# A change to a kernel

A Trainium2 kernel in raw Bass. Each change is traced through the code before it is run; then its result is given, and at the end why.

## The inputs

The reference program's inputs, by name, type and shape:

~~~text
x: float32 [12500, 32]
src: int32 [400000]
dst: int32 [400000]
edge_attr_16: float32 [400000, 16]
edge_attr_32: float32 [400000, 32]
L0_gnn_w1a: float32 [48, 96]
L0_gnn_b1a: float32 [96]
L0_gnn_w1b: float32 [96, 96]
L0_gnn_b1b: float32 [96]
L0_gnn_w2a: float32 [128, 48]
L0_gnn_b2a: float32 [48]
L0_gnn_w2b: float32 [48, 32]
L0_gnn_b2b: float32 [32]
L1_gnn_eps: float32 [1]
~~~

## The kernel

This version passes the check below. Parts that the changes do not touch are left out, as marked.

~~~python
from collections import namedtuple
from contextlib import ExitStack
import concourse.bass as bass
from concourse import mybir
P = 128
WINDOW = 48
WINDOW_SHARE_BITS = 16
WINDOW_SHARE = -(-(1 << WINDOW_SHARE_BITS) // WINDOW)
TILES = 5
CHUNK = TILES * P
SLOTS = 5
ROW_PAD = SLOTS
# ... lines 13 to 30 left out
BATCH_SLOTS = ((0, 1), (2, 3), (4,))
# ... lines 32 to 35 left out
def odd(turn):
    return turn.offset % 2
# ... lines 38 to 42 left out
def spread(ap, count, axis):
    shape = list(ap.shape)
    shape.insert(axis, count)
    return ap.unsqueeze(axis).broadcast_to(shape)
def since(homes, n):
    count = len(homes)
    for back in range(1, count + 1):
        if homes[(n - back) % count] == homes[n]:
            return back
def gnn_kernel(nc, x, src_cols, src_picks, dst_cols, dst_rows, edge16, edge32, w1a, b1a, w1b_t, b1b,
               w2a, b2a, w2b, b2b, eps, out):
    N, D = x.shape
    EDGE_ROWS = edge16.shape[1]
    D_EDGE = EDGE_ROWS // TILES
    PICK_ROW = P - D
    CHUNKS = edge16.shape[0]
    H1 = b1a.shape[0]
    H2 = b2a.shape[0]
    NP = 125
    BLOCKS = N // NP
    ITERS = CHUNKS // SLOTS
    SUMS = H1 + 1
    H2C = H2 + 1
    R_PAD = 64
    PSUM_COLS = 512
    LN_BLOCKS = 20
    LN_STEPS = BLOCKS // LN_BLOCKS
    GROUP = P // D
    GROUPS = BLOCKS // GROUP
    STEP_GROUPS = LN_BLOCKS // GROUP
# ... lines 73 to 82 left out
    PLACES = ITERS * PICK_ROWS
    SUM_COLS = max(N + 2 * WINDOW, P * BLOCKS)
    WIDES = 3
# ... lines 86 to 91 stand in the diff
    assert PITCH * D <= PSUM_COLS and EDGE_ROWS < PICK_ROW and PIECE <= PITCH == BLOCKS - (PIECES - 1) * PIECE
    assert all(block * PIECE_SHARE >> PIECE_SHARE_BITS == block // PIECE for block in range(BLOCKS))
    assert all(end % BATCH == 0 for end in LATE_ENDS) and LATE_ENDS[-1] == BLOCKS and PAIRS * NP <= PSUM_COLS and BATCHES % OUT_PARTS == 0 and BATCH * P <= PSUM_COLS
    projected_rows = nc.dram_tensor("projected_rows", [N, H1], F32, kind="Internal").ap()
    hidden_rows = nc.dram_tensor("hidden_rows", [N, D], F32, kind="Internal").ap()
# ... lines 97 to 100 left out
    with ExitStack() as ctx:
        def sb(name, shape, dt=F32, scope=None):
            return (scope or ctx).enter_context(nc.sbuf_tensor(name, shape, dt))
        def sem(name):
            return ctx.enter_context(nc.semaphore(name))
# ... lines 106 to 111 left out
        w_edge = sb("w_edge", [P, TILES, H1])
# ... lines 113 to 146 left out
        def slots_of(parity):
            return slice(parity * SLOTS, (parity + 1) * SLOTS)
        def edge_r(k, parity):
            return edges[:, parity * SLOTS + k, :].rearrange("p (t d) -> p t d", d=D)
        def edge_t(k, parity):
            return edges[:, parity * SLOTS + k, 0:P]
        gathered = [sb(f"gathered{k}", [P, TILES, H1]) for k in range(SLOTS)]
        messages = sb("messages", [P, SLOTS * TILES, SUMS])
# ... lines 155 to 161 stand in the diff
        opened = sem("opened")
        ramps_ready = sem("ramps_ready")
        destinations_in = sem("destinations_in")
# ... lines 165 to 184 left out
        assert SCRATCH <= SUM_COLS
# ... lines 186 to 194 left out
        def move_rows(engine, to, of, done):
            for rows in SPLIT_ROWS:
                engine.dma_start(to(rows), of(rows)).then_inc(done, 16)
        ROWS_MOVED = 16 * len(SPLIT_ROWS)
        def rows_of_batch(picks, b):
            rows = [pick.row for pick in picks if pick.slot in BATCH_SLOTS[b]]
# ... lines 201 to 212 left out
        def centre(dve, step, s, blocks_of=ln_blocks):
# ... lines 214 to 221 left out
        def add_squares(dve, squares, step, s, blocks_of=ln_blocks):
# ... lines 223 to 226 left out
        def scale(dve, step, s, blocks_of=ln_blocks):
# ... lines 228 to 235 left out
        def square(act, squares, step, s, blocks_of=ln_blocks):
# ... lines 237 to 240 left out
        def root(act, step, s, blocks_of=ln_blocks):
# ... lines 242 to 268 left out
        def subtract_high(engine, blocks, high, p):
            for j, of_piece, of_step in segments(blocks):
                whole_blocks = slice(blocks.start + of_step.start, blocks.start + of_step.stop)
# ... lines 272 to 274 left out
        def copy_high(blocks, high, p):
            for j, of_piece, of_step in segments(blocks):
                last = nc.scalar.copy(piece_of(part_high, j)[:, :, of_piece].rearrange("p f b -> p b f"),
# ... lines 278 to 282 left out
        def gathered_rows(k, row):
            flat = gathered[k][:, :, :].rearrange("p t n -> p (t n)")[:, 0:TILES * row]
            return flat.rearrange("p (t n) -> p t n", n=row)
# ... lines 286 to 291 left out
        def prepare(scope):
            squares, masked = [borrowed_steps(sums[:, 0:SCRATCH_EDGES], s) for s in range(2)], borrowed_steps(
                sums[:, 0:SCRATCH_EDGES], 2)
# ... lines 295 to 300 stand in the diff
            sources_in = sem("sources_in")
            diagonals_in = sem("diagonals_in")
            diagonals_clear = sem("diagonals_clear")
# ... lines 304 to 312 left out
            turned_copied = sem("turned_copied")
# ... lines 314 to 321 left out
            codes_ready = sem("codes_ready")
            places_ready = sem("places_ready")
            codes_turned = sem("codes_turned")
# ... lines 325 to 330 stand in the diff
            def by_scalar(g):
                step, n = divmod(g, STEP_GROUPS)
                return n in (1, 3) if step < CODE_STEP else n < STEP_GROUPS - 1
# ... lines 334 to 336 left out
            def copy_projected(copy, on, g, done):
# ... lines 338 to 340 left out
                copy(projected[0:NP, g % ROW_SLOTS, :, :],
                     bank[2 + g % 2][0:NP, 0:GROUP * H1].rearrange("p (j n) -> p j n", n=H1)).then_inc(done, 1)
            with nc.Block() as block:
                @block.sync
                def _(sp):
                    def load_nodes(step):
                        move_rows(sp, lambda rows: nodes[rows, ln_blocks(step), :],
                                  lambda rows: x_view[rows, ln_blocks(step), :], x_in[step])
# ... lines 349 to 351 left out
                    for j in range(GROUP):
                        sp.dma_start(w_msg[j * D:(j + 1) * D, j, :], w1a[0:D, :]).then_inc(diagonals_in, 16)
# ... lines 354 to 356 left out
                    sp.dma_start(w1b_ext_t[0:H1, 0:H1], w1b_t).then_inc(mean_weights_in, 16)
                    sp.dma_start(w1b_ext_t[0:H1, H1:SUMS], b1b.unsqueeze(1)).then_inc(mean_weights_in, 16)
                    sp.dma_start(w2a_low[0:H1, :], w2a[D:D + H1, :]).then_inc(mean_weights_in, 16)
                    sp.dma_start(sources[:, :, :], src_cols).then_inc(sources_in, 16)
                    for g in range(GROUPS):
                        done, count = moved(g)
                        sp.wait_ge(done, count)
                        move_rows(sp, lambda rows: projected_view[rows, g * GROUP:(g + 1) * GROUP, :],
                                  lambda rows: projected[rows, g % ROW_SLOTS, :, :], rows_out[g % ROW_SLOTS])
                        if g % STEP_GROUPS == 2:
                            k = g // STEP_GROUPS
                            move_rows(sp, lambda rows: by_iter[rows, k, :], lambda rows: dst_rows[rows, k, :], rows_in)
                        if g == TURN_CODES_AFTER + 1:
                            sp.wait_ge(codes_copied, 2)
                            move_rows(sp, lambda rows: owner_rows[rows, :, :], lambda rows: owner_in[rows, :, :],
# ... lines 372 to 375 left out
                def _(act):
                    def copy_turned(g):
# ... lines 378 to 380 left out
                        nc.scalar.copy(hidden_t[:, g % 2, 0:NP], bank[g % 2][:, 0:NP]).then_inc(turned_copied, 1)
                    def copy_self(g):
                        act.wait_ge(self_products, g + 1)
# ... lines 384 to 394 stand in the diff
                    for step in range(LEAD):
                        square(act, squares[step % 2], step, norm)
                    for step in range(LEAD):
                        root(act, step, norm)
                    for step in range(LN_STEPS):
                        ahead = step + LEAD
                        for n, g in enumerate(groups_of(step)):
# ... lines 402 to 404 left out
                            if g and by_scalar(g - 1):
                                copy_projected(nc.scalar.copy, act, g - 1, moved_by_scalar)
# ... lines 407 to 412 left out
                            if g == TURN_CODES_AFTER:
                                act.wait_ge(codes_turned, 2)
                                nc.scalar.copy(owner_in[0:ITERS, 0:FIRST_CODES, :].rearrange("p r e -> p (r e)"),
                                               bank[6][0:ITERS, 0:FIRST_CODES * P]).then_inc(codes_copied, 1)
                                nc.scalar.copy(owner_in[0:ITERS, FIRST_CODES:PICK_ROWS, :].rearrange("p r e -> p (r e)"),
                                               bank[7][0:ITERS, 0:(PICK_ROWS - FIRST_CODES) * P]
# ... lines 419 to 426 left out
                def _(pool):
                    nc.gpsimd.memset(w_msg[:, :, :], 0.0).then_inc(diagonals_clear, 1)
                    nc.gpsimd.memset(w_self[:, :, :], 0.0).then_inc(diagonals_clear, 1)
                    nc.gpsimd.memset(w_out[:, :, :], 0.0).then_inc(diagonals_clear, 1)
                    nc.gpsimd.memset(w_edge[:, :, :], 0.0).then_inc(diagonals_clear, 1)
# ... lines 432 to 444 left out
                    nc.gpsimd.memset(w_mean[H1:SUMS, H2:H2C], 1.0).then_inc(tail_fills, 1)
                    pool.wait_ge(tail_fills, 1)
                    nc.gpsimd.memset(sums[:, SCRATCH:SUM_COLS], 0.0).then_inc(tail_fills, 1)
                    for k in range(SLOTS):
                        nc.gpsimd.memset(message[k][:, :, H1:SUMS], 1.0).then_inc(tail_fills, 1)
# ... lines 450 to 454 left out
                def _(pe):
                    pe.wait_ge(ident_ready, 1)
                    def turn(g):
                        pe.wait_ge(normed, g * GROUP // LN_BLOCKS + 1)
                        if g >= 2:
                            pe.wait_ge(turned_copied, g - 1)
                        nc.tensor.transpose(bank[g % 2][:, 0:NP],
                                            hidden[0:NP, g * GROUP:(g + 1) * GROUP, :].rearrange("p b f -> p (b f)"),
                                            ident[0:NP, 0:NP]).then_inc(turned, 1)
                    turn(0)
                    for g in range(GROUPS):
                        if g + 1 < GROUPS:
# ... lines 467 to 478 stand in the diff
                        nc.tensor.matmul(bank[4 + g % 2][0:NP, 0:GROUP * H2], hidden_t[:, g % 2, 0:NP],
                                         w_self[:, :, :].rearrange("p j n -> p (j n)"), start=True,
                                         stop=True).then_inc(self_products, 1)
                        if g == TURN_CODES_AFTER - 1:
                            pe.wait_ge(codes_ready, 1)
                            for pick in sorted(PICK_TABLE, key=lambda pick: pick.row):
                                first = pick.row < FIRST_CODES
                                to = bank[6] if first else bank[7]
                                column = (pick.row if first else pick.row - FIRST_CODES) * P
                                turn_codes = nc.tensor.transpose(to[0:ITERS, column:column + P],
                                                                 codes[:, :, pick.place], ident[:, :])
                                if pick.row in (FIRST_CODES - 1, PICK_ROWS - 1):
                                    turn_codes.then_inc(codes_turned, 1)
                @block.vector
                def _(dve):
# ... lines 494 to 527 left out
                                                       ).then_inc(codes_ready, 1)
                    def place():
                        nc.vector.scalar_tensor_tensor(out=places[:, :, :].rearrange("p i r -> p (i r)"),
# ... lines 531 to 536 stand in the diff
                    nc.vector.tensor_copy(window_f[:, :], window_i[:, :])
                    nc.vector.tensor_scalar(minus_piece[:, :], piece_i[:, :], -1.0, None, ALU.mult)
                    for step in range(LEAD):
# ... lines 540 to 572 left out
        def sum_near_windows(layer, scope):
            width, row, table = (SUMS, H1, projected_rows) if layer == 0 else (2 * D, D, hidden_rows)
            edge_in = sem(f"edge_in{layer}")
            gather_in = gathers_in[layer]
            multiplied = sem("multiplied") if layer == 0 else None
            added = sem(f"added{layer}")
            indexed = sem(f"indexed{layer}")
            laid_out = sem(f"laid_out{layer}")
            rectified = sem(f"rectified{layer}")
# ... lines 582 to 585 left out
            PICKS = [len(some) for some in picks]
            ROUND = sum(PICKS)
# ... lines 588 to 630 left out
            def owners_of(turn):
                return owner_homes[odd(turn) if layer else 0]
            def wait_for_owners(act, turn):
                if layer == 0:
                    act.wait_ge(owners_in[0][0], 16 * number(turn) + 16)
                else:
                    act.wait_ge(owners_in[1][odd(turn)], 16 * (turn.half + turn.offset // 2) + 16)
            placed_halves = placed_flat.rearrange("p (s f b) -> p s f b", s=2, f=D)
            placed_rows = [placed_halves[:, half, :, :] for half in range(2)]
            def batch_hot(b, parity):
                first = PIECES * P * sum(pick.slot < BATCH_SLOTS[b][0] for pick in picks[1])
                rows = rows_of_batch(picks[parity], b)
                return owner_hot[0:NP, first:first + PIECES * P * (rows.stop - rows.start)]
            def pick_hot(pick, j, parity):
                b = BATCH_OF_SLOT[pick.slot]
                hots = batch_hot(b, parity).rearrange("p (j s e) -> p j s e", j=PIECES, e=P)
                return hots[:, j, pick.row - rows_of_batch(picks[parity], b).start, :]
# ... lines 648 to 659 stand in the diff
            def window_home(k, turn):
                return window_banks[(odd(turn) + k) % 2]
            placed_home = [n % 2 for n in range(ROUND)]
            ramp = {home: bank[home][:, PSUM_COLS - WINDOW:PSUM_COLS] for home in window_banks}
            GEN_STEP = (0, 1, 3) if layer == 0 else (0, 2, 4)
            piece_order = [PIECES - 1, *range(PIECES - 1)]
            products_of_a_pick = [(j, part) for j in piece_order for part in (part_high, part_low)]
            def picks_of(k, turn):
                return [n for n, pick in enumerate(picks[odd(turn)]) if pick.slot == k]
            def tiles_in(k, parity):
                return TILES - sum(pick.slot == k for pick in picks[parity])
            def picks_before(turn):
                return before(turn, *PICKS)
            def place_in_round(n, turn):
                return n + (PICKS[0] if odd(turn) else 0)
            def out_blocks(part):
                return slice(part * BLOCKS // OUT_PARTS, (part + 1) * BLOCKS // OUT_PARTS)
            def picks_ahead(k, turn):
                if layer == 0:
                    return sum(pick.slot < k - 1 for pick in picks[odd(turn)]) - (k == 0)
                return sum(pick.slot < k for pick in picks[odd(turn)])
# ... lines 681 to 684 left out
            with nc.Block(no_gpsimd_drain=True) as block:
                @block.sync
                def _(sp):
# ... lines 688 to 711 left out
                    if layer == 0:
# ... lines 713 to 716 left out
                        for j in range(2):
                            sp.dma_start(w_out[j * R_PAD:j * R_PAD + H2, j, :], w2b).then_inc(late_weights_in, 16)
                            sp.dma_start(w_out[j * R_PAD + H2:j * R_PAD + H2C, j, :],
                                         b2b.unsqueeze(0)).then_inc(late_weights_in, 16)
# ... lines 721 to 740 left out
                def _(pool):
                    def gathers(k, turn, first=False):
                        i = number(turn)
                        pool.wait_ge(rectified, SLOTS * i + (k + 1))
                        if not first:
                            pool.wait_ge(indexed, i)
                            pool.wait_ge(pieces_summed, picks_before(turn) + (ROUND + picks_ahead(k, turn)))
                        pool.sem_inc(opened, 1)
                        for t in range(tiles_in(k, odd(turn))):
# ... lines 750 to 752 left out
                            pool.indirect_dma_start(
                                gathered_rows(k, row)[:, t, :], None, table,
                                bass.IndirectOffsetOnAxis(ap=index(k, odd(turn))[:, t:t + 1], axis=0)
# ... lines 756 to 758 left out
                    with pool.Fori(0, HALVES) as half:
                        for offset in (1, 2):
                            for k in range(SLOTS):
                                gathers(k, Turn(half, offset))
                @block.tensor
                def _(pe):
                    def sum_pieces(n, turn):
                        pick, home = picks[odd(turn)][n], place_in_round(n, turn)
                        pe.wait_ge(owners_hot[BATCH_OF_SLOT[pick.slot]], number(turn) + 1)
                        pe.wait_ge(pieces_placed, picks_before(turn) + (n + ROUND + 1 - since(pick_home, home)))
                        for m, (j, part) in enumerate(products_of_a_pick):
                            rows = piece_of(part, j)
                            last = nc.tensor.matmul(
                                bank[pick_home[home]][:, 0:PITCH * D].rearrange(
                                    "p (f b) -> p f b", b=PITCH)[:, :, 0:rows.shape[2]],
                                pick_hot(pick, j, odd(turn)), rows,
                                start=(m == 0), stop=(m == len(products_of_a_pick) - 1))
                            if m == len(products_of_a_pick) // 2 - 1:
                                last.then_inc(halves_summed, 1)
                        last.then_inc(pieces_summed, 1)
# ... lines 779 to 793 stand in the diff
                        pe.wait_ge(rectified, SLOTS * i + (k + SLOTS + 1))
                        pe.wait_ge(hot, SLOTS * i + (k + 1))
                        pe.wait_ge(summed, SLOTS * i + (k + SLOTS + 1 - len(window_banks)))
                        for t in range(TILES):
                            last = nc.tensor.matmul(bank[window_home(k, turn)][0:summands, 0:WINDOW],
# ... lines 799 to 801 left out
                    def chunks(turn, first=False, last=False):
                        for k in range(SLOTS):
                            if not (last and k + LOOK >= SLOTS):
                                later, slot = at(turn, k + LOOK)
                                for n in picks_of(slot, later):
                                    sum_pieces(n, later)
                            if layer == 0 and not (last and k + 1 >= SLOTS):
                                later, slot = at(turn, k + 1)
                                edge_products(slot, later)
                            if layer == 0 and not (last and k + 2 >= SLOTS):
                                later, slot = at(turn, k + 2)
                                for n in picks_of(slot, later):
                                    turn_pick(n, later)
                            if not (first and k == 0):
                                earlier, slot = at(turn, k - 1)
# ... lines 817 to 819 left out
                    pe.sem_inc(pieces_summed, ROUND)
                    if layer == 0:
                        pe.sem_inc(multiplied, SLOTS)
                        pe.sem_inc(picks_turned, ROUND)
# ... lines 824 to 842 left out
                    if layer:
                        pe.wait_ge(summed, SLOTS * ITERS + SLOTS)
                        for q in range(BATCHES):
                            if q >= len(bank):
                                pe.wait_ge(joined, q - len(bank) + 1)
                            for j in range(BATCH):
                                last = nc.tensor.transpose(bank[q % len(bank)][0:NP, j * P:(j + 1) * P],
# ... lines 850 to 852 left out
                def _(act):
                    def make_hots(b, turn):
# ... lines 855 to 857 left out
                        act.wait_ge(pieces_summed, picks_before(past) + (ROUND + used[-1] + 1))
                        whole_batch = batch_hot(b, odd(turn))
                        hots = whole_batch.rearrange("p (j e) -> p j e", j=PIECES)
                        rows = owners_of(turn)[0:NP, rows_of_batch(picks[odd(turn)], b), :].rearrange("p r e -> p (r e)")
                        for j in range(PIECES):
                            last = nc.scalar.activation(hots[:, j, :], rows, ACT.Square,
# ... lines 864 to 866 left out
                        nc.scalar.activation(whole_batch, whole_batch.bitcast(F32), ACT.Relu, bias=1.0,
                                             scale=-1.0).then_inc(owners_hot[b], 1)
                    def copy_pick(n, turn):
# ... lines 870 to 876 stand in the diff
                        act.wait_ge(windows, SLOTS * i + (k + 1))
                        if layer:
                            act.wait_ge(rows_split, SLOTS * i + (k + 1))
                            nc.scalar.activation(message_parts[:, k, :, 0:2 * D], message[k][:, :, 0:2 * D],
                                                 ACT.Relu).then_inc(rectified, 1)
                        else:
                            act.wait_ge(added, SLOTS * i + (k + SLOTS + 1))
# ... lines 884 to 890 stand in the diff
                        i, slots = number(turn), slots_of(odd(turn))
                        if layer == 0:
                            act.dma_start(edges[0:EDGE_ROWS, slots, 0:P],
# ... lines 894 to 899 left out
                    def chunks(turn, last=False):
                        for k in range(SLOTS):
# ... lines 902 to 904 left out
                            if layer == 0 and not (last and k + 2 >= SLOTS):
                                later, slot = at(turn, k + 2)
                                for n in picks_of(slot, later):
# ... lines 908 to 912 left out
                    act.sem_inc(rectified, SLOTS)
                    if layer == 0:
                        act.sem_inc(picks_copied, ROUND)
# ... lines 916 to 934 left out
                def _(dve):
# ... lines 936 to 956 left out
                    def find_offsets():
                        dve.wait_ge(bounds_in, 48)
                        dve.wait_ge(destinations_in, 16)
                        nc.vector.tensor_tensor(offsets, destinations[:, :, :],
                                                spread(base_all[:, :], TILES, 2), ALU.subtract).then_inc(offset_ready, 1)
# ... lines 962 to 970 left out
                    def select(n, turn):
                        pick, place = picks[odd(turn)][n], place_in_round(n, turn)
                        placed = placed_rows[placed_home[place]]
                        done = picks_before(turn)
                        dve.wait_ge(pieces_summed, done + (n + ROUND + 1))
                        dve.wait_ge(picked, done + (n + ROUND + 1 - since(placed_home, place)))
                        dve.wait_ge(laid_out, 2 * number(turn) + 2)
                        nc.vector.scalar_tensor_tensor(
                            out=placed[:, :, :], in0=spread(window_f[:, 0:PITCH], D, 1),
                            scalar=places_now[:, odd(turn), pick.place:pick.place + 1],
                            in1=bank[pick_home[place]][:, 0:PITCH * D].rearrange("p (f b) -> p f b", f=D),
                            op0=ALU.is_equal, op1=ALU.mult).then_inc(pieces_placed, 1)
                        dve.wait_ge(pieces_placed, done + (n + ROUND + 1))
                        if layer == 0:
                            dve.wait_ge(picks_turned, done + (n + ROUND + 1 - since(wide_home, place)))
                            rows = wide_rows[wide_home[place]][:, PICK_ROW:P]
                        else:
                            dve.wait_ge(rectified, SLOTS * number(turn) + (pick.slot + 1))
                            rows = gathered_rows(pick.slot, row)[:, pick.tile, :]
                        nc.vector.tensor_reduce(rows, placed[:, :, :], AX.X, ALU.add).then_inc(picked, 1)
                    def mark(k, turn):
# ... lines 992 to 994 left out
                        nc.vector.tensor_tensor(
                            onehot[k][:, :, :], spread(ramp[window_home(k, turn)], TILES, 1),
                            spread(offsets_now[:, odd(turn), k, :], WINDOW, 2), ALU.is_equal).then_inc(hot, 1)
                    def add_edges(k, turn):
                        i, counts = number(turn), [16 * tiles_in(k, parity) for parity in range(2)]
# ... lines 1000 to 1013 stand in the diff
                        rows = gathered_rows(k, row)
                        high, low_rest = message[k][:, :, 0:D], message[k][:, :, D:2 * D]
                        dve.wait_ge(added, SLOTS * i + (k + SLOTS + 1))
                        nc.vector.tensor_scalar(high.bitcast(I32), rows.bitcast(I32), HIGH_BITS, HIGH_BITS,
# ... lines 1018 to 1020 left out
                        nc.vector.tensor_tensor(low_rest, rows, high, ALU.subtract).then_inc(rows_split, 1)
# ... lines 1022 to 1024 left out
                    def add_window(k, turn, base):
# ... lines 1026 to 1028 left out
                        nc.vector.tensor_tensor(sums[0:width, bass.ds(base, WINDOW)],
                                                sums[0:width, bass.ds(base, WINDOW)],
                                                bank[window_home(k, turn)][0:width, 0:WINDOW],
                                                ALU.add).then_inc(summed, 1)
                    def lay_out(turn):
                        i, parity = number(turn), odd(turn)
# ... lines 1035 to 1042 left out
                    def chunks(turn, first=False, last=False):
# ... lines 1044 to 1046 left out
                        for k in range(SLOTS):
                            earlier, slot = at(turn, k - 2)
# ... lines 1049 to 1056 left out
                            if not (last and k + SELECT >= SLOTS):
                                later, slot = at(turn, k + SELECT)
                                for n in picks_of(slot, later):
                                    select(n, later)
                    for home in ramp:
                        nc.vector.tensor_copy(ramp[home], window_f[:, :]).then_inc(ramps_ready, 1)
                    dve.sem_inc(added, SLOTS)
                    dve.sem_inc(summed, SLOTS)
                    dve.sem_inc(pieces_placed, ROUND)
                    dve.sem_inc(picked, ROUND)
# ... lines 1067 to 1096 left out
                    def join(q, half, done):
                        b = slice(q * BATCH, (q + 1) * BATCH)
                        turned_rows = bank[q % len(bank)][0:NP, 0:BATCH * P].rearrange("p (b n) -> p b n", n=P)
                        nc.vector.tensor_tensor(nodes[0:NP, b, :], nodes[0:NP, b, :],
                                                turned_rows[:, :, half * D:(half + 1) * D], ALU.add).then_inc(done, 1)
# ... lines 1102 to 1109 left out
        def sum_far_windows(layer):
            width, row, table = (SUMS, H1, projected_rows) if layer == 0 else (D, D, hidden_rows)
# ... lines 1112 to 1116 left out
            added, moved, hot, window = far_added, far_moved, far_hot, far_window
# ... lines 1118 to 1121 left out
            def chunk_messages(i, k):
                chunk = SLOTS * i + k
                with nc.Block() as block:
                    @block.sync
                    def _(sp):
                        sp.dma_start(index(0, 0), src_cols[:, bass.ds(chunk, 1), :].rearrange("p o t -> p (o t)")
                                     ).then_inc(staged, 16)
                        if layer == 0:
                            sp.dma_start(edge_t(0, 0)[0:EDGE_ROWS, :], edge16[bass.ds(chunk, 1), :, :].rearrange(
# ... lines 1131 to 1135 left out
                    def _(pool):
                        pool.wait_ge(staged, 16)
                        for t in range(TILES):
                            pool.indirect_dma_start(
                                gathered_rows(0, row)[:, t, :], None, table,
                                bass.IndirectOffsetOnAxis(ap=index(0, 0)[:, t:t + 1], axis=0)
                            ).then_inc(gather_in[k], 16)
                    @block.tensor
# ... lines 1144 to 1151 stand in the diff
                        act.wait_ge(added, 1)
                        nc.scalar.activation(message[0][:, :, 0:row], gathered_rows(0, row), ACT.Relu)
                    @block.vector
                    def _(dve):
# ... lines 1156 to 1158 left out
                        if layer == 0:
                            dve.wait_ge(multiplied, 1)
                            other = bank[0][:, 0:TILES * H1].rearrange("p (t n) -> p t n", n=H1)
                        else:
                            dve.wait_ge(edge_in, 16)
                            other = edge_r(0, 0)
                        nc.vector.tensor_tensor(gathered_rows(0, row), gathered_rows(0, row), other,
                                                ALU.add).then_inc(added, 1)
                clear(staged, edge_in, multiplied, added)
            def add_window(base, w):
                with nc.Block() as block:
                    @block.vector
                    def _(dve):
# ... lines 1172 to 1174 left out
                        nc.vector.tensor_tensor(far_onehot, spread(window_f[:, :], TILES, 1),
                                                spread(far_offset[:, :], WINDOW, 2), ALU.is_equal).then_inc(hot, 1)
# ... lines 1177 to 1206 left out
        def update_nodes(scope):
            inverse = sb("inverse", [P, 2, BATCH], scope=scope)
            update = sb("update", [P, AHEAD, BATCH, R_PAD], scope=scope)
# ... lines 1210 to 1222 left out
            turned_copied = sem("turned_copied1")
# ... lines 1224 to 1240 left out
            with nc.Block(no_gpsimd_drain=True) as block:
                @block.tensor
                def _(pe):
# ... lines 1244 to 1251 left out
                    def turn(q):
# ... lines 1253 to 1255 left out
                        if q >= 2:
                            pe.wait_ge(turned_copied, q - 1)
# ... lines 1258 to 1266 left out
                    for q in range(BATCHES):
                        if q + 1 < BATCHES:
                            turn(q + 1)
                        pe.wait_ge(turned_copied, q + 1)
# ... lines 1271 to 1281 left out
                def _(act):
                    def rectify(q):
                        act.wait_ge(shifted, q + 1)
                        nc.scalar.activation(update[0:NP, q % AHEAD, :, 0:H2], update[0:NP, q % AHEAD, :, 0:H2],
                                             ACT.Relu).then_inc(updates, 1)
# ... lines 1287 to 1296 left out
                    for q in range(BATCHES):
# ... lines 1298 to 1302 left out
                        nc.scalar.copy(update_t[:, q % 2, :, 0:NP],
                                       bank[TURN + q % 2][:, 0:PAIRS * NP].rearrange("p (j n) -> p j n", n=NP)
                                       ).then_inc(turned_copied, 1)
# ... lines 1306 to 1317 left out
                def _(dve):
                    def first_layer(q):
# ... lines 1320 to 1329 left out
                        nc.vector.tensor_tensor(update[0:NP, s, :, 0:H2], view[:, :, 0:H2],
                                                spread(inverse[0:NP, 1, :], H2, 2), ALU.mult).then_inc(scaled, 1)
# ... lines 1332 to 1425 left out
~~~

## The check

Each version is built for the chip and then run in the instruction-level simulator with its race detector on. The run must end, and the outputs must be finite and agree with the reference within bounds. A version can fail by a data race, a semaphore race, a deadlock, NaN or inf, wrong values, a read of memory that it has not written, or a refusal by the build. The simulator fills memory that was never written with NaN and refuses most reads of bytes that still belong to an earlier tile.

## Change 1, to the kernel above

~~~diff
--- before.py
+++ after.py
@@ -86,6 +86,7 @@
     SPLIT_ROWS = (slice(0, 112), slice(112, NP))
     assert ITERS == NP and 2 * D <= SUMS
     assert NP * BLOCKS == N and ITERS * SLOTS == CHUNKS and LN_BLOCKS * LN_STEPS == BLOCKS
+    assert TILES // 2 * D_EDGE == 32 and TILES % 2
     assert GROUP * GROUPS == BLOCKS and BATCH * BATCHES == BLOCKS and LN_BLOCKS % BATCH == 0
     assert (WINDOW - 1) * WINDOW_SHARE < 1 << WINDOW_SHARE_BITS and ITERS < P and H2C <= R_PAD and BATCH * H2C <= PSUM_COLS
     assert PIECES >= 3 and STEP_GROUPS == SLOTS and LN_STEPS >= 3 and PITCH <= WINDOW
@@ -155,7 +156,8 @@
         message = [messages[:, k * TILES:(k + 1) * TILES, :] for k in range(SLOTS)]
         owner_in = sb("owner_in", [P, PICK_ROWS, P])
         wide_rows = [sb(f"wide_rows{s}", [P, P]) for s in range(WIDES)]
-        bank = [ctx.enter_context(nc.psum_tensor(f"bank{k}", [P, PSUM_COLS], F32)) for k in range(8)]
+        banks = ctx.enter_context(nc.psum_tensor("banks", [P, 8 * PSUM_COLS], F32))
+        bank = [banks[:, k * PSUM_COLS:(k + 1) * PSUM_COLS] for k in range(8)]
         gathers_in = [[sem(f"gather_in{layer}_{k}") for k in range(SLOTS)] for layer in range(2)]
         bounds_in = sem("bounds_in")
         rows_in = sem("rows_in")
@@ -295,6 +297,8 @@
             w_msg = sb("w_msg", [P, GROUP, H1], scope=scope)
             w_self = sb("w_self", [P, GROUP, H2], scope=scope)
             projected = sb("projected", [P, ROW_SLOTS, GROUP, H1], scope=scope)
+            bias_row = sb("bias_row", [1, GROUP, H1], scope=scope)
+            one_row = sb("one_row", [1, NP], scope=scope)
             hidden_t = sb("hidden_t", [P, 2, P], scope=scope)
             x_in = [sem(f"x_in{step}") for step in range(LN_STEPS)]
             edge_weights_in = sem("edge_weights_in")
@@ -325,6 +329,8 @@
             codes_copied = sem("codes_copied")
             N_DIAGONALS = 2 * GROUP
             N_EDGE_WEIGHTS = TILES + 2
+            bias_in = sem("bias_in")
+            ones_ready = sem("ones_ready")
             LEAD = 2
             CODE_STEP = LN_STEPS - 2
             TURN_CODES_AFTER = GROUPS - 3
@@ -384,11 +390,12 @@
                         nc.scalar.copy(self_part[0:NP, g * GROUP:(g + 1) * GROUP, :],
                                        bank[4 + g % 2][0:NP, 0:GROUP * H2].rearrange("p (j n) -> p j n", n=H2)
                                        ).then_inc(self_copied, 1)
+                    act.dma_start(bias_row[:, :, :], spread(b1a.unsqueeze(0), GROUP, 1)).then_inc(bias_in, 16)
                     act.wait_ge(diagonals_clear, 4)
                     for t in range(TILES):
                         act.dma_start(w_edge[t * D_EDGE:(t + 1) * D_EDGE, t, :], w1a[D:D + D_EDGE, :]
                                       ).then_inc(edge_weights_in, 16)
-                    act.dma_start(w_edge[EDGE_ROWS:EDGE_ROWS + 1, :, :], spread(b1a.unsqueeze(0), TILES, 1)
+                    act.dma_start(w_edge[EDGE_ROWS:EDGE_ROWS + 1, TILES - 1, :], b1a.unsqueeze(0)
                                   ).then_inc(edge_weights_in, 16)
                     act.dma_start(w_edge[PICK_ROW:P, TILES - 1, :], w1a[0:D, :]).then_inc(edge_weights_in, 16)
                     act.wait_ge(ln_eps_ready, 1)
@@ -467,12 +474,16 @@
                             turn(g + 1)
                         if g == 0:
                             pe.wait_ge(diagonals_in, 16 * N_DIAGONALS)
-                        pe.wait_ge(turned_copied, g + 1)
+                            pe.wait_ge(bias_in, 16)
+                            pe.wait_ge(ones_ready, 1)
                         if g >= 2:
                             done, count = moved(g - 2)
                             pe.wait_ge(done, count)
+                        nc.tensor.matmul(bank[2 + g % 2][0:NP, 0:GROUP * H1], one_row[:, :],
+                                         bias_row[:, :, :].rearrange("p j n -> p (j n)"), start=True, stop=False)
+                        pe.wait_ge(turned_copied, g + 1)
                         nc.tensor.matmul(bank[2 + g % 2][0:NP, 0:GROUP * H1], hidden_t[:, g % 2, 0:NP],
-                                         w_msg[:, :, :].rearrange("p j n -> p (j n)"), start=True,
+                                         w_msg[:, :, :].rearrange("p j n -> p (j n)"), start=False,
                                          stop=True).then_inc(products, 1)
                         if g >= 2:
                             pe.wait_ge(self_copied, g - 1)
@@ -531,6 +542,7 @@
                                                        in0=picked_source, scalar=float(-PIECE), in1=block_of,
                                                        op0=ALU.mult, op1=ALU.add).then_inc(places_ready, 1)
                     nc.vector.memset(ln_eps[:, :], LN_EPS).then_inc(ln_eps_ready, 1)
+                    nc.vector.memset(one_row[:, :], 1.0).then_inc(ones_ready, 1)
                     nc.vector.memset(zero_col[:, :], 0.0)
                     nc.vector.memset(edges[64:PICK_ROW, :, 0:P], 1.0)
                     dve.wait_ge(counted, 2)
@@ -648,12 +660,27 @@
             if layer == 0:
                 LOOK, SELECT = 3, 3
                 edge_home = [k % 3 for k in range(SLOTS)]
-                pick_home = [5 + n % 2 for n in range(ROUND)]
+                pick_home = [6 + n % 2 for n in range(ROUND)]
                 wide_home = [0, 1, 2, 0, 1] * 2
             else:
                 LOOK, SELECT = 2, 1
                 pick_home = [0, 1, 2, 5, 6, 7, 0, 1, 2, 5, 6, 7, 2, 5]
-            window_banks = (3, 4)
+            window_banks = (4, 5) if layer == 0 else (3, 4)
+            turned_pick = bank[3][:, PSUM_COLS - P:PSUM_COLS]
+            FRONT = TILES // 2
+            FRONT_ROWS = FRONT * D_EDGE
+            FRONT_HOMES = (((0, 0), (1, 0)), ((0, 1), (1, 1)), ((2, 0), (3, 0)))
+            def front_start(k, half):
+                home, place = FRONT_HOMES[edge_home[k]][half]
+                return home * PSUM_COLS + place * FRONT * H1
+            def front_product(k, half):
+                start = front_start(k, half)
+                return banks[:, start:start + FRONT * H1]
+            def both_fronts(k):
+                start, step = front_start(k, 0), front_start(k, 1) - front_start(k, 0)
+                return banks[:, start:start + 2 * step].rearrange("p (s c) -> p s c", s=2)[:, :, 0:FRONT * H1]
+            def last_product(k):
+                return bank[edge_home[k]][:, 2 * FRONT * H1:TILES * H1]
             summands = width if layer == 0 else SUMMANDS
             def summand(k, t):
                 return message[k][:, t, 0:width] if layer == 0 else message_parts[:, k, t, :]
@@ -779,15 +806,19 @@
                     def turn_pick(n, turn):
                         pe.wait_ge(picked, picks_before(turn) + (n + ROUND + 1))
                         pe.wait_ge(picks_copied, picks_before(turn) + (n + ROUND))
-                        nc.tensor.transpose(bank[7][:, 0:P], wide_rows[wide_home[place_in_round(n, turn)]][:, :],
+                        nc.tensor.transpose(turned_pick, wide_rows[wide_home[place_in_round(n, turn)]][:, :],
                                             ident[:, :]).then_inc(picks_turned, 1)
                     def edge_products(k, turn):
                         i = number(turn)
                         pe.wait_ge(edge_in, 16 * i + 16)
+                        pe.wait_ge(rectified, SLOTS * i + (k + SLOTS + 1 - since(edge_home, k)))
+                        for half in range(2):
+                            rows = slice(half * FRONT_ROWS, (half + 1) * FRONT_ROWS)
+                            nc.tensor.matmul(front_product(k, half), edge_t(k, odd(turn))[rows, :],
+                                             w_edge[rows, half * FRONT:(half + 1) * FRONT, :].rearrange(
+                                                 "p t n -> p (t n)"), start=True, stop=True)
                         pe.wait_ge(picks_copied, picks_before(turn) + (picks_of(k, turn)[0] + ROUND + 1))
-                        pe.wait_ge(rectified, SLOTS * i + (k + SLOTS + 1 - since(edge_home, k)))
-                        nc.tensor.matmul(bank[edge_home[k]][:, 0:TILES * H1], edge_t(k, odd(turn)),
-                                         w_edge[:, :, :].rearrange("p t n -> p (t n)"),
+                        nc.tensor.matmul(last_product(k), edge_t(k, odd(turn)), w_edge[:, TILES - 1, :],
                                          start=True, stop=True).then_inc(multiplied, 1)
                     def scatter(k, turn):
                         i = number(turn)
@@ -870,7 +901,7 @@
                         act.wait_ge(picks_turned, picks_before(turn) + (n + ROUND + 1))
                         slot = picks[odd(turn)][n].slot
                         act.wait_ge(multiplied, SLOTS * number(turn) + (slot + 1))
-                        nc.scalar.copy(edge_t(slot, odd(turn))[PICK_ROW:P, :], bank[7][PICK_ROW:P, 0:P]
+                        nc.scalar.copy(edge_t(slot, odd(turn))[PICK_ROW:P, :], turned_pick[PICK_ROW:P, :]
                                        ).then_inc(picks_copied, 1)
                     def rectify(k, turn):
                         i = number(turn)
@@ -884,7 +915,7 @@
                             tiles = tiles_in(k, odd(turn))
                             act.wait_ge(multiplied, SLOTS * i + (k + SLOTS + 1))
                             nc.scalar.activation(message[k][:, TILES - 1, 0:row],
-                                                 bank[edge_home[k]][:, (TILES - 1) * H1:TILES * H1], ACT.Relu)
+                                                 last_product(k), ACT.Relu)
                             nc.scalar.activation(message[k][:, 0:tiles, 0:row], gathered_rows(k, row)[:, 0:tiles, :],
                                                  ACT.Relu).then_inc(rectified, 1)
                     def load_edges(turn):
@@ -1000,14 +1031,13 @@
                         dve.wait_ge(gather_in[k], before(turn, *counts) + counts[odd(turn)])
                         if layer == 0:
                             dve.wait_ge(multiplied, SLOTS * i + (k + SLOTS + 1))
-                            tiles = tiles_in(k, odd(turn))
-                            other = bank[edge_home[k]][:, 0:tiles * H1].rearrange("p (t n) -> p t n", n=H1)
+                            other = both_fronts(k)
+                            rows = gathered_rows(k, row)[:, 0:2 * FRONT, :].rearrange("p (s t) n -> p s (t n)", s=2)
                         else:
                             dve.wait_ge(edge_in, 16 * i + 16)
                             dve.wait_ge(picked, picks_before(turn) + (picks_of(k, turn)[-1] + ROUND + 1))
-                            tiles = TILES
                             other = edge_r(k, odd(turn))
-                        rows = gathered_rows(k, row)[:, 0:tiles, :]
+                            rows = gathered_rows(k, row)
                         nc.vector.tensor_tensor(rows, rows, other, ALU.add).then_inc(added, 1)
                     def split_rows(k, turn):
                         i = number(turn)
@@ -1144,8 +1174,8 @@
                     def _(pe):
                         if layer == 0:
                             pe.wait_ge(edge_in, 16)
-                            nc.tensor.matmul(bank[0][:, 0:TILES * H1], edge_t(0, 0)[0:EDGE_ROWS + 1, :],
-                                             w_edge[0:EDGE_ROWS + 1, :, :].rearrange("p t n -> p (t n)"),
+                            nc.tensor.matmul(bank[0][:, 0:TILES * H1], edge_t(0, 0)[0:EDGE_ROWS, :],
+                                             w_edge[0:EDGE_ROWS, :, :].rearrange("p t n -> p (t n)"),
                                              start=True, stop=True).then_inc(multiplied, 1)
                     @block.scalar
                     def _(act):
~~~

### Trace

1. Hunks in order.
- Assert: `TILES // 2 * D_EDGE == 32`, so D_EDGE = 16 and EDGE_ROWS = 80.
- The eight `bank{k}` tensors become slices of one `banks` tensor [128, 4096] fp32.
- New SBUF tensors `bias_row` [1, GROUP, H1] and `one_row` [1, NP].
- New semaphores `bias_in`, `ones_ready`.
- ACT loads `bias_row`; the bias row of `w_edge` is kept only for tile 4.
- PE in `prepare`: a K=1 bias matmul opens the group in bank[2 + g % 2], and the `w_msg` matmul follows with `start=False`.
- DVE sets `one_row` to 1.0.
- Layer 0 homes: `pick_home` 6/7, `window_banks` (4, 5), `turned_pick` = bank[3][384:512], fronts in banks 0 to 3, `last_product` in bank[edge_home[k]].
- `turn_pick` writes `turned_pick`; `edge_products` becomes two K=32 front matmuls and one last matmul.
- `copy_pick` reads `turned_pick`; `rectify` reads `last_product`.
- `add_edges` reads `both_fronts`.
- The far matmul drops row EDGE_ROWS.

2. The `prepare` hunks. The `bias_in` DMA adds 16 and PE waits for 16 at g = 0. `ones_ready` gets 1 and PE waits for 1. The bias matmul follows `moved(g - 2)`, which frees bank[2 + g % 2]. Both matmuls write [0:125, 0:GROUP*H1]; the first has start=True, so the second adds. lhsT [1, 125] and rhs [1, GROUP*H1] both start at partition 0 in SBUF, which is legal. The two matmuls use overlapping rows of the array (row 0 and rows 0 to 127), so they are not separate row tiles. The `self` matmul still follows the `turned_copied` wait. This part closes on `pe.wait_ge(done, count)`.

3. Values. Every gathered row from `projected_rows` now carries b1a. Fronts use `w_edge[0:32, 0:2]` and `w_edge[32:64, 2:4]`, which hold the block-diagonal weights for tiles 0 to 3. The last product uses `w_edge[:, 4, :]`: rows 64 to 79 the edge weights, row 80 the bias, rows PICK_ROW to 127 `w1a[0:D]`. The bias appears once for each tile. In the far path, all five tiles are gathered and row 80 is left out, so the bias is also counted once. `add_edges` now assumes four gathered tiles; `PICK_TABLE` is left out, so that count is not traced.

4. Bank map for layer 0, with edge_home = [0, 1, 2, 0, 1]. From `TILES * H1 <= 512`, H1 is at most 102; write W = 2*H1.
- home 0: fronts at bank 0 [0, W) and bank 1 [0, W); last in bank 0 [4H1, 5H1).
- home 1: fronts at bank 0 [W, 2W) and bank 1 [W, 2W); last in bank 1 [4H1, 5H1).
- home 2: fronts at bank 2 [0, W) and bank 3 [0, W); last in bank 2.
- `turned_pick`: bank 3 [384, 512).
`both_fronts` spans 1024 columns from its start with step 512. The largest end is bank 2 start + 1024 = 2048, which is in bounds. The later step of 512 elements stays inside a 4096-column row. The two fronts go to different banks, so the row tiles at partitions 0 and 32 do not meet each other. Columns are disjoint everywhere: the fronts end at 2W = 4H1 at the latest, where the last products start, and in bank 3 W ≤ 204 < 384. Before the change each slot owned one whole bank; now banks 0, 1 and 3 have two owners each.

5. What counts as a conflict? The Trainium skill, "PSUM — Partial Sum Buffer", states that two engines on one bank and quadrant at once collide even on disjoint columns, and that guards must go by bank, not by address. All these accesses cover 128 partitions, except `copy_pick`, which covers PICK_ROW to 127.

6. Does slot 1's front write meet slot 0's read? In PE `chunks`, step k calls `edge_products(k + 1)`. For slot 1 of turn i the wait before the fronts is `rectified >= 5i + (1 + 6 - since)`. `since(edge_home, 1)`: back 1 gives home 0, back 2 gives slot 4 with home 1, so since = 2 and the wait is 5i + 5. `rectified` starts at 5 (`act.sem_inc(rectified, SLOTS)`) and rectify of global chunk n raises it to n + 6. So 5i + 5 means chunk 5i − 1, slot 4 of the previous turn. Slot 0 of turn i is not covered.
Meanwhile DVE `add_edges(0)` waits only for `gather_in[0]` and `multiplied >= 5i + 6`, which the last matmul of slot 0 sets. It then reads bank 0 [0, W) and bank 1 [0, W). PE next writes slot 1's fronts into bank 0 [W, 2W) and bank 1 [W, 2W). The remaining printed wait, `edge_in`, is a DMA count. Between the two `edge_products` calls PE runs `turn_pick`, `scatter` of an earlier chunk and `sum_pieces`. `scatter` of chunk c waits `rectified >= c + 6`, and the one issued before `edge_products(1)` belongs to chunk 5i − 2 at the latest, by `at(turn, k - 1)` standing after `edge_products`. For i = 0: `add_edges(0)` at `multiplied >= 6`, fronts of slot 1 at `rectified >= 5`, met at the start. For a middle turn i = 60: 306 against 305. The last turn, i = 124, gives 626 against 625. On every turn the PE write and the DVE read share banks 0 and 1 with no printed wait between them.

7. Does another wait close it indirectly? `sum_pieces` waits on `pieces_placed`, and `turn_pick` on `picked`; both are raised by DVE `select`. DVE `chunks` handles `at(turn, k - 2)` and selects `k + 3`; lines 1049 to 1056, which place `add_edges`, are left out. `turn_pick` for slot 1 needs its `select`, issued at DVE step k = −2 relative to the turn. `add_edges(0)` does not precede that: it belongs to DVE step k = 0, and DVE issues its steps in program order. The old layout, three separate banks with since = 2 or 3, was built to let PE run one chunk ahead of DVE, which agrees with no such order existing. The suspicion stands.

8. Further pairs of the same kind.
- Slot 4's fronts (since = 3, wait 5i + 8, chunk 5i + 2... corrected: 4 + 6 − 3 = 7, so 5i + 7, chunk 5i + 1) write banks 0 and 1 while slot 3 is read by DVE and by ACT `rectify` in bank 0.
- Slot 0 of the next turn (since = 2, wait 5i + 4 in its own i, chunk slot 3) writes banks 0 and 1 while slot 4 is still being read.
- Bank 3: `turn_pick` writes and `copy_pick` reads [384, 512) while DVE reads slot 2's second front at [0, W); `turn_pick` waits only on `picked` and `picks_copied`.
- ACT `rectify(0)` reads bank 0 after `added`, yet unordered against slot 1's writes.

9. Remaining places. Window banks 4/5 and pick banks 6/7 keep their own waits (`summed`, `pieces_placed`), and bank 7 is freed by the move of the transpose. In `prepare`, banks 6 and 7 belong to an earlier block. The moved `rectified` wait asks for the same value as before and sits ahead of `picks_copied`; neither depends on the new front matmuls, so no cycle appears. All front matmuls and the last product use start=True and stop=True, and the transpose into `turned_pick` is a single instruction, so no group stays open in banks 0 to 3 for the cleared written-bits to harm. The PSUM total is 8 × 2 KiB = 16 KiB per partition, exactly the size.

10. Weighing. Values, bounds and semaphore counts trace clean. The sharing of banks 0, 1 and 3 between neighbouring slots is left unordered by the printed waits from the first turn on, on every schedule in the detector's sense. The doubt is whether the detector treats disjoint columns of one bank inside the single `banks` tensor as a conflict; the Trainium skill does not say how the simulator tracks this. The check names PSUM bank conflicts among its races, so the forecast is a data race at slot 1's front matmuls against `add_edges(0)`.

Verdict before the run: it fails with a data race (chance of passing: 36 in 100).

### Result

The version failed with a data race.

~~~text
PsumBankConflict: PSUM bank conflict (core 0): DVE READ(banks) and the earlier PE WRITE(banks) both use PSUM bank 0, partitions 0-31, and nothing orders them: the earlier instruction is PE instruction #170 and engine DVE is only synchronized with PE instructions through #155.
Prior Instruction I-1279 :  PE Matmult wait:S[rectified0]>=5 out=[dt.float32@banks_set+192:[[4096, 128], [1, 192]]] in=[dt.float32@w_edge_set:[[480, 32], [1, 192]], dt.float32@edges_set+160:[[1600, 32], [1, 128]]] start_tensor_calc=True stop_tensor_calc=True tile_size=(32, 128) tile_position=(0, 0) 
Current Instruction I-2535 : DVE TensorTensor wait:S[multiplied]>=6 out=[dt.float32@gathered0_set:[[480, 128], [1, 384]]] in=[dt.float32@gathered0_set:[[480, 128], [1, 384]], dt.float32@banks_set:[[4096, 128], [512, 2], [1, 192]]] op=AluOpType.add  update:S[added0]++1
~~~

## Trying a fix

Step 6 found this: I-1279, waiting `rectified0`>=5, is slot 1's first front at `banks`+192; I-2535, waiting `multiplied`>=6, is slot 0's `add_edges`. `FRONT_HOMES` shares bank 0. Exclusive bank pairs by chunk parity also clear steps 8's pairs; one pick bank frees bank 7.

~~~diff
--- before.py
+++ after.py
@@ -660,6 +660,5 @@
             if layer == 0:
                 LOOK, SELECT = 3, 3
-                edge_home = [k % 3 for k in range(SLOTS)]
-                pick_home = [6 + n % 2 for n in range(ROUND)]
+                pick_home = [6] * ROUND
                 wide_home = [0, 1, 2, 0, 1] * 2
             else:
@@ -667,19 +666,17 @@
                 pick_home = [0, 1, 2, 5, 6, 7, 0, 1, 2, 5, 6, 7, 2, 5]
             window_banks = (4, 5) if layer == 0 else (3, 4)
-            turned_pick = bank[3][:, PSUM_COLS - P:PSUM_COLS]
+            turned_pick = bank[7][:, 0:P]
             FRONT = TILES // 2
             FRONT_ROWS = FRONT * D_EDGE
-            FRONT_HOMES = (((0, 0), (1, 0)), ((0, 1), (1, 1)), ((2, 0), (3, 0)))
-            def front_start(k, half):
-                home, place = FRONT_HOMES[edge_home[k]][half]
-                return home * PSUM_COLS + place * FRONT * H1
-            def front_product(k, half):
-                start = front_start(k, half)
-                return banks[:, start:start + FRONT * H1]
-            def both_fronts(k):
-                start, step = front_start(k, 0), front_start(k, 1) - front_start(k, 0)
-                return banks[:, start:start + 2 * step].rearrange("p (s c) -> p s c", s=2)[:, :, 0:FRONT * H1]
-            def last_product(k):
-                return bank[edge_home[k]][:, 2 * FRONT * H1:TILES * H1]
+            PRODUCT_HOMES = 2
+            def product_bank(k, turn):
+                return 2 * ((odd(turn) + k) % PRODUCT_HOMES)
+            def front_product(k, half, turn):
+                return bank[product_bank(k, turn) + half][:, 0:FRONT * H1]
+            def both_fronts(k, turn):
+                start = product_bank(k, turn) * PSUM_COLS
+                return banks[:, start:start + 2 * PSUM_COLS].rearrange("p (s c) -> p s c", s=2)[:, :, 0:FRONT * H1]
+            def last_product(k, turn):
+                return bank[product_bank(k, turn)][:, 2 * FRONT * H1:TILES * H1]
             summands = width if layer == 0 else SUMMANDS
             def summand(k, t):
@@ -812,12 +809,12 @@
                         i = number(turn)
                         pe.wait_ge(edge_in, 16 * i + 16)
-                        pe.wait_ge(rectified, SLOTS * i + (k + SLOTS + 1 - since(edge_home, k)))
+                        pe.wait_ge(rectified, SLOTS * i + (k + SLOTS + 1 - PRODUCT_HOMES))
                         for half in range(2):
                             rows = slice(half * FRONT_ROWS, (half + 1) * FRONT_ROWS)
-                            nc.tensor.matmul(front_product(k, half), edge_t(k, odd(turn))[rows, :],
+                            nc.tensor.matmul(front_product(k, half, turn), edge_t(k, odd(turn))[rows, :],
                                              w_edge[rows, half * FRONT:(half + 1) * FRONT, :].rearrange(
                                                  "p t n -> p (t n)"), start=True, stop=True)
                         pe.wait_ge(picks_copied, picks_before(turn) + (picks_of(k, turn)[0] + ROUND + 1))
-                        nc.tensor.matmul(last_product(k), edge_t(k, odd(turn)), w_edge[:, TILES - 1, :],
+                        nc.tensor.matmul(last_product(k, turn), edge_t(k, odd(turn)), w_edge[:, TILES - 1, :],
                                          start=True, stop=True).then_inc(multiplied, 1)
                     def scatter(k, turn):
@@ -916,5 +913,5 @@
                             act.wait_ge(multiplied, SLOTS * i + (k + SLOTS + 1))
                             nc.scalar.activation(message[k][:, TILES - 1, 0:row],
-                                                 last_product(k), ACT.Relu)
+                                                 last_product(k, turn), ACT.Relu)
                             nc.scalar.activation(message[k][:, 0:tiles, 0:row], gathered_rows(k, row)[:, 0:tiles, :],
                                                  ACT.Relu).then_inc(rectified, 1)
@@ -1032,5 +1029,5 @@
                         if layer == 0:
                             dve.wait_ge(multiplied, SLOTS * i + (k + SLOTS + 1))
-                            other = both_fronts(k)
+                            other = both_fronts(k, turn)
                             rows = gathered_rows(k, row)[:, 0:2 * FRONT, :].rearrange("p (s t) n -> p s (t n)", s=2)
                         else:
~~~

Each chunk owns banks 0 and 1 or 2 and 3, and its next writer waits for `rectified` two chunks back, which follows the DVE and ACT reads. Bank 7 holds only turned picks. Bank 6 makes `sum_pieces` wait for the preceding pick's `pieces_placed`; the printed LOOK and SELECT are both 3, so this likely closes no cycle. Left-out chunk order, or a left-out use of `edge_home`, is the remaining risk. Chance of passing: 82 in 100.

The patched version passed the check.

The run confirms that a bank pair per chunk and one pick bank clear the race without a deadlock; it does not test the hunks singly (not run on a chip). The patch cures the fault. It gives up the second pick bank's overlap and the longer reuse distance of slots 2, 3 and 4. "Bank 7 holds only turned picks" is true of layer 0's loop alone: layer 1's `pick_home` lists 7. The deadlock forecast guessed at left-out chunk order.

## Why change 1 failed

The rule is on the Trainium skill page "PSUM — Partial Sum Buffer": two engines that access one bank and quadrant at the same time collide even on disjoint columns. Before the change each home had a whole bank, so the `since(edge_home, k)` wait covered the bank. By that page a chip raises `PSUM_COLLISION` and the read mostly gets wrong data when the two accesses overlap in time (not run).

The trace in hindsight. Step 6 decided it.

Step 4, "each slot owned one whole bank", is false: slots 0 and 3 took bank 0 in turn, slots 1 and 4 bank 1. Step 7, "since = 2 or 3", is false: the values are 2, 2, 5, 3, 3. Step 10, "The check names PSUM bank conflicts among its races", is false: the check lists a data race and a semaphore race and does not mention banks. The same step's "sharing of banks 0, 1 and 3 between neighbouring slots" is false for bank 3: slot 2's second front shares it with `turned_pick`, and no other slot's product lies there.

Step 2 (`moved`), step 6 (the calls between the two `edge_products`) and step 7 (the place of `add_edges`) rested in part on left-out lines. The result settles step 10's doubt: the detector tracks banks inside the single `banks` tensor. It also shows that no indirect wait ordered the pair. No message reports the pairs of step 8, so the failing run does not confirm them; the patched version separates their banks as well.

To carry over. When a change packs the outputs of several slots into disjoint columns of one PSUM bank, list for each bank and 32-partition quadrant every engine that writes or reads it, and check that any two accesses by different engines are ordered, reads against reads included. A wait that covers only the matmul's own columns is not enough.
